# A change to a kernel

A Trainium2 kernel in Tile for eight cores. Each change is traced through the code before it is run; then its result is given, and at the end why.

## The inputs

From the reference program:

~~~python
kernel_name = 'mk_flamingo_gated_d1_seqx_r4_95759a'
_drawn_inputs = setup_float32
def setup_float32(seed: int=0):
    np.random.seed(seed)
    _w = jnp.asarray
    def _rec_inputs():
        import jax
        import jax.numpy as jnp
        _rk = jax.random.key(0)
        x = 7.22e-05 + 1 * jax.random.normal(jax.random.fold_in(_rk, 1), (16, 128, 512), jnp.float32)
        _lenS = 128 - jax.random.randint(jax.random.fold_in(_rk, 7), (16,), 0, max(1, 128 // 4) + 1, jnp.int32)
        _lenS2 = 128 - jax.random.randint(jax.random.fold_in(_rk, 8), (16,), 0, max(1, 128 // 4) + 1, jnp.int32)
        _ctx_2048P = jax.random.normal(jax.random.fold_in(_rk, 11), (16, 16, 512), jnp.float32)
        _ctx_2048c = jax.random.dirichlet(jax.random.fold_in(_rk, 511), 0.3 * jnp.ones((16,), jnp.float32), (16, 128))
        _ctx_2048t = jnp.einsum('bsk,bkd->bsd', _ctx_2048c, _ctx_2048P)
        _ctx_2048t = _ctx_2048t * jax.lax.rsqrt(jnp.mean(jnp.square(_ctx_2048t)) + 1e-12) * 0.953939
        ctx_2048 = 4.13588e-05 + 0.999923 * (_ctx_2048t + 0.3 * jax.random.normal(jax.random.fold_in(_rk, 611), (16, 128, 512), jnp.float32))
        _g = jax.random.normal(jax.random.fold_in(_rk, 9001), (2, 1), jnp.float32)
        _g = jnp.sign(_g) * jnp.maximum(jnp.abs(_g), 1.0) + (_g == 0) * 1.0
        g_xattn = _g[0]
        g_ffn = _g[1]
        return (x, ctx_2048, g_xattn, g_ffn)
    x, ctx_2048, g_xattn, g_ffn = _rec_inputs()
    def _L0_xattn_setup():
        import jax, jax.numpy as jnp
        import numpy as np
        N_HEAD = 8
        key = jax.random.key(0)
        k1, k2, k3 = jax.random.split(key, 3)
        b, d, m = (4, 256, 512)
        c, n = (256, 512)
        q = jax.random.normal(k1, (b, d, m), dtype=jnp.float32)
        k = jax.random.normal(k2, (d // d * b, d, n), dtype=jnp.float32).reshape(b, d, n)
        v = jax.random.normal(k3, (b, c, n), dtype=jnp.float32)
        return {'q': q, 'k': k, 'v': v}
    _L0_xattn_all = _L0_xattn_setup()
    _L0_xattn_in = {k: v for k, v in _L0_xattn_all.items() if k in ()}
    del _L0_xattn_all
    def _L0_ffn_setup():
        import jax, jax.numpy as jnp
        import numpy as np
        B, S, H, E = (4, 512, 512, 8)
        key = jax.random.key(0)
        k_x, k_wg, k_w, k_b = jax.random.split(key, 4)
        x = jax.random.normal(k_x, (B, S, H), dtype=jnp.float32)
        wg = jax.random.normal(k_wg, (H, E), dtype=jnp.float32) * (1.0 / np.sqrt(H))
        W = jax.random.normal(k_w, (E, H, H), dtype=jnp.float32) * (1.0 / np.sqrt(H))
        b = jax.random.normal(k_b, (E, H), dtype=jnp.float32) * 0.01
        return {'x': x, 'wg': wg, 'W': W, 'b': b}
    _L0_ffn_all = _L0_ffn_setup()
    _L0_ffn_in = {k: v for k, v in _L0_ffn_all.items() if k in ('wg', 'W', 'b')}
    del _L0_ffn_all
    return {'x': x, 'ctx_2048': ctx_2048, 'g_xattn': g_xattn, 'g_ffn': g_ffn, 'L0_ffn_wg': _L0_ffn_in['wg'], 'L0_ffn_W': _L0_ffn_in['W'], 'L0_ffn_b': _L0_ffn_in['b']}
def setup_float32(seed=0):
    import zlib
    import numpy as np
    out = dict(_drawn_inputs(seed))
    spreads = {}
    factors = {'L0_ffn_b': 8.0}
    for name, (base, spread) in spreads.items():
        noise = np.random.default_rng([zlib.crc32(name.encode()), seed]).standard_normal(out[name].shape)
        drawn = base * np.exp(spread * noise) if base else spread * noise
        out[name] = jnp.asarray(drawn.astype(out[name].dtype))
    for name, factor in factors.items():
        out[name] = (out[name] * factor).astype(out[name].dtype)
    return out
def setup_inputs():
    return {k: jnp.asarray(v).astype(jnp.bfloat16) for k, v in setup_float32(0).items()}
~~~

## The kernel

This version passes the check below.

~~~python
import concourse.bass as bass
from concourse import mybir
from concourse.masks import make_identity
ALU = mybir.AluOpType
ACTF = mybir.ActivationFunctionType
AX = mybir.AxisListType
BF = mybir.dt.bfloat16
F32 = mybir.dt.float32
U32 = mybir.dt.uint32
GROUPS = [list(range(8))]
SHARD = ("core_a", "core_b", "hbm")
def input_shard_spec():
    return {
        "x": (SHARD, None, None),
        "ctx_2048": (SHARD, None, None),
        "L0_ffn_W": (SHARD, None, None),
    }
def kernel(tc, ins, outs):
    nc = tc.nc
    x, ctx = ins["x"], ins["ctx_2048"]
    W, wg, bias = ins["L0_ffn_W"], ins["L0_ffn_wg"], ins["L0_ffn_b"]
    gx, gf = ins["g_xattn"], ins["g_ffn"]
    out = outs[0]
    V, G, S, T = nc.vector, nc.gpsimd, nc.scalar, nc.tensor
    with (
        tc.sbuf_pool(name="const", bufs=1) as cp,
        tc.sbuf_pool(name="work", bufs=2) as wp,
        tc.sbuf_pool(name="probs", bufs=3) as pp,
        tc.psum_pool(name="ps_s3", bufs=1) as ps3,
        tc.psum_pool(name="ps_s2", bufs=1) as ps2,
        tc.psum_pool(name="ps_a", bufs=1) as psa,
        tc.psum_pool(name="ps_o", bufs=1) as pso,
        tc.psum_pool(name="ps_x", bufs=1) as psx,
    ):
        x0 = [cp.tile([128, 512], BF, name=f"x0{b}") for b in range(2)]
        kk = [cp.tile([128, 512], BF, name=f"kk{b}") for b in range(2)]
        wsb = cp.tile([128, 4, 512], BF, name="wsb")
        wgs = cp.tile([128, 4, 8], BF, name="wgs")
        bsb = cp.tile([40, 512], BF, name="bsb")
        th_in = cp.tile([128, 2], BF, name="th_in")
        th = cp.tile([128, 2], F32, name="th")
        nc.sync.dma_start(out=x0[0][:], in_=x[0])
        S.dma_start(out=kk[0][:], in_=ctx[0])
        nc.sync.dma_start(out=wsb[:], in_=W[0].rearrange("(c p) h -> p c h", p=128))
        S.dma_start(out=x0[1][:], in_=x[1])
        S.dma_start(out=kk[1][:], in_=ctx[1])
        nc.sync.dma_start(out=wgs[:], in_=wg.rearrange("(c p) e -> p c e", p=128))
        nc.sync.dma_start(out=bsb[32:40, :], in_=bias[:, :])
        nc.sync.dma_start(out=th_in[:, 0:1], in_=gx[None, :].to_broadcast([128, 1]))
        xT = [cp.tile([128, 4, 128], BF, name=f"xT{b}") for b in range(2)]
        vT = [cp.tile([128, 4, 8, 17], BF, name=f"vT{b}") for b in range(2)]
        qh = [[cp.tile([128, 512], BF, name=f"qh{b}{p}") for p in range(2)] for b in range(2)]
        dummy = cp.tile([128, 1], F32, name="dummy")
        pidx = cp.tile([128, 1], mybir.dt.int32, name="pidx")
        par_i = cp.tile([128, 1], mybir.dt.int32, name="par_i")
        mpar = cp.tile([128, 2], F32, name="mpar")
        nhalf = cp.tile([128, 1], F32, name="nhalf")
        ident = cp.tile([128, 128], BF, name="ident")
        avg = cp.tile([128, 128], BF, name="avg")
        sel = cp.tile([8, 8, 128], BF, name="sel")
        iota8 = cp.tile([128, 8], F32, name="iota8")
        def consts():
            V.memset(dummy[:], 0.0)
            S.activation(dummy[:], dummy[:], ACTF.Exp)
            G.iota(pidx[:], pattern=[[0, 1]], base=0, channel_multiplier=1)
            G.memset(nhalf[:], -0.5)
            make_identity(nc, ident[:])
            for b in range(2):
                V.memset(vT[b][:, :, :, 16:17], 1.0)
            V.memset(avg[:], 1.0 / 512)
            V.tensor_scalar(par_i[:], pidx[:], 4, 1, ALU.logical_shift_right, ALU.bitwise_and)
            V.tensor_copy(mpar[:, 1:2], par_i[:])
            V.tensor_scalar(mpar[:, 0:1], mpar[:, 1:2], -1.0, 1.0, ALU.mult, ALU.add)
        def consts2():
            G.dma_start(out=th_in[:, 1:2], in_=gf[None, :].to_broadcast([128, 1]))
            G.iota(
                iota8[:], pattern=[[1, 8]], base=0, channel_multiplier=0, allow_small_or_imprecise_dtypes=True
            )
            G.memset(sel[:], 0.0)
            G.affine_select(
                out=sel[:], in_=sel[:], pattern=[[-1, 8], [0, 128]], compare_op=ALU.not_equal,
                fill=1.0, base=0, channel_multiplier=1,
            )
        def rstd_of(dst, var_ap, n):
            ve = wp.tile([128, 1], F32, name="ve")
            V.tensor_scalar(ve[:n], var_ap, 1e-5, None, ALU.add)
            G.tensor_tensor(dst, ve[:n], nhalf[:n], ALU.pow)
        stat = {}
        def prep(b):
            st = wp.tile([128, 6], F32, name="bnst")
            V.bn_stats(st[:], x0[b][:])
            ag = cp.tile([128, 2], F32, name=f"bnag{b}")
            V.bn_aggr(ag[:], st[:])
            rs = wp.tile([128, 1], F32, name="rs")
            rstd_of(rs[:], ag[:, 1:2], 128)
            rm = cp.tile([128, 2], F32, name=f"rm{b}")
            V.tensor_scalar(rm[:], mpar[:], rs[:], None, ALU.mult)
            stat[b] = (ag, rm)
        def prep_q(b, p):
            ag, rm = stat[b]
            V.tensor_scalar(qh[b][p][:], x0[b][:], ag[:, 0:1], rm[:, p : p + 1], ALU.subtract, ALU.mult)
        def tr_v(b):
            tv = psx.tile([128, 4, 128], BF, name="xx")
            for c in range(4):
                T.transpose(tv[:, c], kk[b][:, c * 128 : (c + 1) * 128], ident[:])
            V.tensor_copy(vT[b][:, :, :, 0:16], tv[:].rearrange("p c (h r) -> p c h r", h=8))
        def tr_x(b):
            tx = psx.tile([128, 4, 128], BF, name="xx")
            for c in range(4):
                T.transpose(tx[:, c], x0[b][:, c * 128 : (c + 1) * 128], ident[:])
            V.tensor_copy(xT[b][:], tx[:])
        wT = cp.tile([128, 4, 512], BF, name="wT")
        wall = cp.tile([128, 8, 2048], BF, name="wall")
        def w_tr(c):
            tw = psx.tile([128, 512], BF, name="xx")
            for o in range(4):
                T.transpose(tw[:, o * 128 : (o + 1) * 128], wsb[:, o, c * 128 : (c + 1) * 128], ident[:])
            V.tensor_copy(wT[:, c], tw[:])
        def w_gather():
            with tc.collective(replica_groups=GROUPS, shared_outs=[wall[:]], sems=1) as cc:
                inc = cc.remote_dma_broadcast_einops(
                    wall[:], wT[:].rearrange("p c o -> p (c o)"), remote_sem=cc.sems[0], repeat="R p f -> S p R f"
                )
                cc.wait_inc(cc.sems[0], inc, acquire=[wall[:]])
        items = [(2 * b + p, c, j) for b in range(2) for p in range(2) for c in range(4) for j in range(4)]
        units, i = [], 0
        while i < 64:
            n = 3 if len(units) % 2 == 0 else 2
            units.append(items[i : i + n])
            i += n
        acc = {}
        def qk_exp(u):
            its = units[u]
            n = 3 if u % 2 == 0 else 2
            sp = (ps3 if u % 2 == 0 else ps2).tile([128, n, 512], F32, name=f"s{n}")
            for k, (g, c, j) in enumerate(its):
                b, p = g // 2, g % 2
                T.matmul(
                    sp[:, k], lhsT=kk[b][32 * j : 32 * j + 32, c * 128 : (c + 1) * 128],
                    rhs=qh[b][p][32 * j : 32 * j + 32, :], start=True, stop=True,
                )
            pr = pp.tile([128, n, 512], BF, name=f"p{n}")
            S.activation(pr[:, : len(its)], sp[:, : len(its)], ACTF.Exp, scale=0.25)
            return pr
        def pv(pr, k, g, c, j):
            b, p = g // 2, g % 2
            if c == 0 and j == 0:
                acc[g] = psa.tile([128, 4, 4, 17], F32, name="acc")
            for mc in range(4):
                T.matmul(
                    acc[g][:, mc, j], lhsT=pr[:, k, mc * 128 : (mc + 1) * 128], rhs=vT[b][:, c, 2 * j + p],
                    start=(c == 0 and j == 0 and mc == 0), stop=(c == 3 and j == 3 and mc == 3),
                    skip_group_check=True,
                )
        def act_tiles(nm, dt):
            return [cp.tile([128, 4, 128], dt, name=f"{nm}{b}") for b in range(2)]
        x1T, x1b = act_tiles("x1T", F32), act_tiles("x1b", BF)
        xh, xl, sq = act_tiles("xh", BF), act_tiles("xl", BF), act_tiles("sq", BF)
        def part(t, p):
            return t[:].rearrange("p a (j q r) -> p q a j r", j=4, q=2)[:, p]
        def post_attn(g):
            b, p = g // 2, g % 2
            a = acc[g]
            rec = wp.tile([128, 4, 4], F32, name="rec")
            V.reciprocal(rec[:], a[:, :, :, 16])
            at = wp.tile([128, 4, 4, 16], F32, name="at")
            V.scalar_tensor_tensor(
                at[:].rearrange("p a j r -> p (a j) r"), a[:, :, :, 0:16].rearrange("p a j r -> p (a j) r"),
                th[:, 0:1], rec[:].rearrange("p a j -> p (a j)").unsqueeze(2).to_broadcast([128, 16, 16]),
                ALU.mult, ALU.mult,
            )
            V.tensor_tensor(part(x1T[b], p), at[:], part(xT[b], p), ALU.add)
            V.tensor_copy(part(x1b[b], p), part(x1T[b], p))
        def center(g):
            b, p = g // 2, g % 2
            m = psx.tile([128, 4, 16], F32, name="xx")
            for mc in range(4):
                T.matmul(m[:], lhsT=avg[:], rhs=part(x1b[b], p)[:, mc], start=mc == 0, stop=mc == 3)
            xc = wp.tile([128, 4, 4, 16], F32, name="xc")
            V.tensor_tensor(xc[:], part(x1T[b], p), m[:].unsqueeze(1).to_broadcast([128, 4, 4, 16]), ALU.subtract)
            V.tensor_copy(part(xh[b], p), xc[:])
            V.tensor_tensor(part(xl[b], p), xc[:], part(xh[b], p), ALU.subtract)
            V.tensor_tensor(part(sq[b], p), part(xh[b], p), part(xh[b], p), ALU.mult)
        def ffn(b):
            n = 128
            tail = b == 1
            center(2 * b + 1)
            yield 150, 1700, False
            lg = psx.tile([n, 9], F32, name="xx")
            for mc in range(4):
                T.matmul(lg[:, 0:8], lhsT=xh[b][:, mc], rhs=wgs[:, mc], start=mc == 0, stop=False, skip_group_check=True)
                T.matmul(lg[:, 0:8], lhsT=xl[b][:, mc], rhs=wgs[:, mc], start=False, stop=False, skip_group_check=True)
            for mc in range(4):
                T.matmul(lg[:, 8:9], lhsT=sq[b][:, mc], rhs=avg[:, 0:1], start=False, stop=mc == 3, skip_group_check=True)
            rs = wp.tile([n, 1], F32, name="rs2")
            rstd_of(rs[:], lg[:, 8:9], n)
            ls = wp.tile([n, 8], F32, name="ls")
            V.tensor_copy(ls[:], lg[:, 0:8])
            mx = wp.tile([n, 8], F32, name="mx")
            V.max(mx[:], ls[:])
            mi = wp.tile([n, 8], U32, name="mi")
            V.max_index(mi[:], mx[:], ls[:])
            mif = wp.tile([n, 1], F32, name="mif")
            V.tensor_copy(mif[:], mi[:, 0:1])
            nm = wp.tile([n, 1], F32, name="nm")
            V.tensor_scalar(nm[:], mx[:, 0:1], rs[:], -1.0, ALU.mult, ALU.mult)
            ex = wp.tile([n, 8], F32, name="ex")
            sm = wp.tile([n, 1], F32, name="sm")
            S.activation(ex[:], ls[:], ACTF.Exp, bias=nm[:], scale=rs[:], accum_out=sm[:])
            gt = wp.tile([n, 1], F32, name="gt")
            V.reciprocal(gt[:], sm[:])
            V.tensor_tensor(gt[:], gt[:], th[:n, 1:2], ALU.mult)
            cc = wp.tile([n, 40], BF, name="cc")
            V.memset(cc[:], 0.0)
            V.tensor_scalar(cc[:, 32:40], iota8[:n], mif[:], gt[:], ALU.is_equal, ALU.mult)
            V.tensor_scalar(cc[:, 0:8], cc[:, 32:40], rs[:], None, ALU.mult)
            yield 350, 2500, False
            ct = psx.tile([40, n], BF, name="xx")
            T.transpose(ct[:], cc[:], ident[:n, :n])
            cs = wp.tile([40, n], BF, name="cs")
            V.tensor_copy(cs[:], ct[:])
            yield 80, 400, False
            xm = wp.tile([128, 8, 4, n], BF, name="xm")
            for h in range(2):
                mp = psx.tile([128, 4, n], F32, name="xx")
                for e in range(4):
                    T.matmul(mp[:, e], lhsT=sel[:, h * 4 + e], rhs=cs[0:8], start=True, stop=True)
                ms = wp.tile([128, 4, n], BF, name="ms")
                if tail:
                    S.copy(ms[:], mp[:])
                else:
                    V.tensor_copy(ms[:], mp[:])
                for e in range(4):
                    V.tensor_tensor(
                        xm[:, h * 4 + e], xh[b][:],
                        ms[:, e].unsqueeze(1).to_broadcast([128, 4, n]), ALU.mult
                    )
                yield 500, 800, False
            ov = out.rearrange("(r b) t f -> b t r f", b=2)[b]
            pieces = [(0, 512)] if b == 0 else [(0, 256), (256, 512)]
            ys = []
            for lo, hi in pieces:
                f = hi - lo
                if not tail:
                    o = pso.tile([128, 512], F32, name="o")
                elif lo == 0:
                    o = ps2.tile([128, 2, 512], F32, name="s2")[:, 0, 0:f]
                else:
                    o = ps3.tile([128, 3, 512], F32, name="s3")[:, 0, 0:f]
                for mc in range(lo // 128, hi // 128):
                    T.matmul(
                        o[:, mc * 128 - lo : mc * 128 - lo + 128], lhsT=x1b[b][:, mc], rhs=ident[:],
                        start=mc == lo // 128, stop=False, skip_group_check=True,
                    )
                T.matmul(
                    o[:, 0:f], lhsT=cs[32:40], rhs=bsb[32:40, lo:hi],
                    start=False, stop=False, skip_group_check=True,
                )
                yield 600, 0, True
                for e in range(8):
                    for mc in range(4):
                        T.matmul(
                            o[:, 0:f], lhsT=xm[:, e, mc], rhs=wall[:, e, mc * 512 + lo : mc * 512 + hi],
                            start=False, stop=e == 7 and mc == 3, skip_group_check=True,
                        )
                        yield f * 0.52 + 16, 0, True
                y = cp.tile([128, f], BF, name=f"y{b}{lo}")
                if tail:
                    hf = f // 2
                    S.copy(y[:, 0:hf], o[:, 0:hf])
                    V.tensor_copy(y[:, hf:f], o[:, hf:f])
                else:
                    V.tensor_copy(y[:], o[:, 0:f])
                ys.append((y, lo, hi))
            evs = [cp.tile([128, 8, hi - lo], BF, name=f"ev{b}{lo}") for _, lo, hi in ys]
            with tc.collective(replica_groups=GROUPS, shared_outs=[ev[:] for ev in evs], sems=len(ys)) as cc2:
                incs = [
                    cc2.remote_dma_broadcast_einops(ev[:], y[:], remote_sem=sem, repeat="R p f -> S p R f")
                    for ev, (y, lo, hi), sem in zip(evs, ys, cc2.sems)
                ]
                for ev, (y, lo, hi), sem, inc in zip(evs, ys, cc2.sems, incs):
                    cc2.wait_inc(sem, inc, acquire=[ev[:]])
                    nc.sync.dma_start(out=ov[:, :, lo:hi], in_=ev[:])
            yield 0, 0, True
        class Task:
            def __init__(self, gen, ready):
                self.gen, self.ready, self.bulk = gen, ready, False
        back = []
        now = 0.0
        def run_back(budget):
            used = 0.0
            while True:
                for t in list(back):
                    if t.ready <= now + used and (not t.bulk or used < budget):
                        break
                else:
                    return used
                try:
                    cost, delay, t.bulk = next(t.gen)
                    used += cost
                    t.ready = now + used + delay
                except StopIteration:
                    back.remove(t)
        def once(fn, cost):
            fn()
            yield cost, 0, False
        PE, ACT, DVE, POOL = (
            mybir.EngineType.PE, mybir.EngineType.Activation, mybir.EngineType.DVE, mybir.EngineType.Pool,
        )
        nu = len(units)
        prs, pend = {}, []
        bulk_on = False
        with tc.manual_schedule(engines={PE, ACT, DVE, POOL}):
            consts()
            prep(0)
            prep_q(0, 0)
            tr_v(0)
            consts2()
            prs[0] = qk_exp(0)
            w_tr(0)
            prs[1] = qk_exp(1)
        with tc.manual_schedule(engines={PE, ACT}):
            back += [Task(once(lambda c=c: w_tr(c), 450), c * 1000) for c in range(1, 4)]
            back.append(Task(once(w_gather, 0), 4001))
            prep_q(0, 1)
            prep(1)
            back.append(Task(once(lambda: tr_x(0), 450), 5000))
            for p in range(2):
                prep_q(1, p)
            back.append(Task(once(lambda: tr_v(1), 450), 8000))
            back.append(Task(once(lambda: tr_x(1), 450), 10000))
            for u in range(nu + 3):
                t_exp, t_pe = 0.0, 0.0
                if u < nu:
                    t_exp = len(units[u]) * 427 + 50
                if u + 1 < nu and u + 1 not in prs:
                    prs[u + 1] = qk_exp(u + 1)
                    t_pe += 480 if bulk_on else 645
                if u == 4:
                    S.activation(th[:], th_in[:], ACTF.Tanh)
                if 1 <= u <= nu:
                    pend += [(prs[u - 1], k, it) for k, it in enumerate(units[u - 1])]
                hold = False
                while pend and not hold:
                    pr, k, it = pend.pop(0)
                    pv(pr, k, *it)
                    t_pe += 108
                    if it[1] == 3 and it[2] == 3:
                        post_attn(it[0])
                        hold = True
                        if it[0] % 2 == 0:
                            back.append(Task(once(lambda g=it[0]: center(g), 150), now + 2500))
                        else:
                            back.append(Task(ffn(it[0] // 2), now + 2200))
                bulk_on = any(t.bulk for t in back)
                bg = run_back(max(t_exp - t_pe, 500 if bulk_on else 0))
                now += max(t_exp, t_pe + bg)
            while back:
                if run_back(200) == 0:
                    now += 100
~~~

## The check

Each version is built for the chip and then run in the instruction-level simulator with its race detector on. The run must end, and the outputs must be finite and agree with the reference within bounds. A version can fail by a data race, a semaphore race, a deadlock, NaN or inf, wrong values, a read of memory that it has not written, or a refusal by the build. The simulator fills memory that was never written with NaN and refuses most reads of bytes that still belong to an earlier tile. Tile gives a tile its slot at its first write; tiles of one tag take their slots in the order in which the code first writes them, while other ready work may be reordered; a deadlock over slots is found when the kernel is built.

## Change 1, to the kernel above

~~~diff
--- before.py
+++ after.py
@@ -1,3 +1,4 @@
+import math
 import concourse.bass as bass
 from concourse import mybir
 from concourse.masks import make_identity
@@ -58,6 +59,7 @@
         ident = cp.tile([128, 128], BF, name="ident")
         avg = cp.tile([128, 128], BF, name="avg")
         sel = cp.tile([8, 8, 128], BF, name="sel")
+        ebase = cp.tile([128, 1], F32, name="ebase")
         iota8 = cp.tile([128, 8], F32, name="iota8")
         def consts():
             V.memset(dummy[:], 0.0)
@@ -68,11 +70,11 @@
             for b in range(2):
                 V.memset(vT[b][:, :, :, 16:17], 1.0)
             V.memset(avg[:], 1.0 / 512)
+            V.memset(ebase[:], math.e)
             V.tensor_scalar(par_i[:], pidx[:], 4, 1, ALU.logical_shift_right, ALU.bitwise_and)
             V.tensor_copy(mpar[:, 1:2], par_i[:])
             V.tensor_scalar(mpar[:, 0:1], mpar[:, 1:2], -1.0, 1.0, ALU.mult, ALU.add)
         def consts2():
-            G.dma_start(out=th_in[:, 1:2], in_=gf[None, :].to_broadcast([128, 1]))
             G.iota(
                 iota8[:], pattern=[[1, 8]], base=0, channel_multiplier=0, allow_small_or_imprecise_dtypes=True
             )
@@ -81,6 +83,7 @@
                 out=sel[:], in_=sel[:], pattern=[[-1, 8], [0, 128]], compare_op=ALU.not_equal,
                 fill=1.0, base=0, channel_multiplier=1,
             )
+            G.dma_start(out=th_in[:, 1:2], in_=gf[None, :].to_broadcast([128, 1]))
         def rstd_of(dst, var_ap, n):
             ve = wp.tile([128, 1], F32, name="ve")
             V.tensor_scalar(ve[:n], var_ap, 1e-5, None, ALU.add)
@@ -202,11 +205,17 @@
             V.max_index(mi[:], mx[:], ls[:])
             mif = wp.tile([n, 1], F32, name="mif")
             V.tensor_copy(mif[:], mi[:, 0:1])
-            nm = wp.tile([n, 1], F32, name="nm")
-            V.tensor_scalar(nm[:], mx[:, 0:1], rs[:], -1.0, ALU.mult, ALU.mult)
             ex = wp.tile([n, 8], F32, name="ex")
             sm = wp.tile([n, 1], F32, name="sm")
-            S.activation(ex[:], ls[:], ACTF.Exp, bias=nm[:], scale=rs[:], accum_out=sm[:])
+            if tail:
+                nm = wp.tile([n, 1], F32, name="nm")
+                V.tensor_scalar(nm[:], mx[:, 0:1], rs[:], -1.0, ALU.mult, ALU.mult)
+                S.activation(ex[:], ls[:], ACTF.Exp, bias=nm[:], scale=rs[:], accum_out=sm[:])
+            else:
+                df = wp.tile([n, 8], F32, name="df")
+                V.tensor_scalar(df[:], ls[:], mx[:, 0:1], rs[:], ALU.subtract, ALU.mult)
+                G.tensor_tensor(ex[:], ebase[:n].to_broadcast([n, 8]), df[:], ALU.pow)
+                V.reduce_sum(sm[:], ex[:], axis=AX.X)
             gt = wp.tile([n, 1], F32, name="gt")
             V.reciprocal(gt[:], sm[:])
             V.tensor_tensor(gt[:], gt[:], th[:n, 1:2], ALU.mult)
@@ -221,7 +230,7 @@
             V.tensor_copy(cs[:], ct[:])
             yield 80, 400, False
             xm = wp.tile([128, 8, 4, n], BF, name="xm")
-            for h in range(2):
+            def masks(h):
                 mp = psx.tile([128, 4, n], F32, name="xx")
                 for e in range(4):
                     T.matmul(mp[:, e], lhsT=sel[:, h * 4 + e], rhs=cs[0:8], start=True, stop=True)
@@ -232,12 +241,12 @@
                     V.tensor_copy(ms[:], mp[:])
                 for e in range(4):
                     V.tensor_tensor(
-                        xm[:, h * 4 + e], xh[b][:],
-                        ms[:, e].unsqueeze(1).to_broadcast([128, 4, n]), ALU.mult
+                        xm[:, h * 4 + e], xh[b][:], ms[:, e].unsqueeze(1).to_broadcast([128, 4, n]), ALU.mult
                     )
-                yield 500, 800, False
+            masks(0)
+            yield 400, 900, False
             ov = out.rearrange("(r b) t f -> b t r f", b=2)[b]
-            pieces = [(0, 512)] if b == 0 else [(0, 256), (256, 512)]
+            pieces = [(0, 512)] if b == 0 else [(0, 384), (384, 512)]
             ys = []
             for lo, hi in pieces:
                 f = hi - lo
@@ -253,10 +262,12 @@
                         start=mc == lo // 128, stop=False, skip_group_check=True,
                     )
                 T.matmul(
-                    o[:, 0:f], lhsT=cs[32:40], rhs=bsb[32:40, lo:hi],
-                    start=False, stop=False, skip_group_check=True,
+                    o[:, 0:f], lhsT=cs[32:40], rhs=bsb[32:40, lo:hi], start=False, stop=False, skip_group_check=True
                 )
-                yield 600, 0, True
+                if lo == 0:
+                    yield 700, 500, False
+                    masks(1)
+                    yield 400, 0, True
                 for e in range(8):
                     for mc in range(4):
                         T.matmul(
@@ -285,76 +296,103 @@
         class Task:
             def __init__(self, gen, ready):
                 self.gen, self.ready, self.bulk = gen, ready, False
-        back = []
-        now = 0.0
-        def run_back(budget):
-            used = 0.0
-            while True:
-                for t in list(back):
-                    if t.ready <= now + used and (not t.bulk or used < budget):
-                        break
-                else:
-                    return used
-                try:
-                    cost, delay, t.bulk = next(t.gen)
-                    used += cost
-                    t.ready = now + used + delay
-                except StopIteration:
-                    back.remove(t)
         def once(fn, cost):
             fn()
             yield cost, 0, False
+        back = []
+        def step_back(t, bulk_ok):
+            for task in list(back):
+                if task.ready > t or (task.bulk and not bulk_ok):
+                    continue
+                try:
+                    cost, delay, task.bulk = next(task.gen)
+                except StopIteration:
+                    back.remove(task)
+                    return 0.0
+                task.ready = t + cost + delay
+                return cost
+            return None
         PE, ACT, DVE, POOL = (
             mybir.EngineType.PE, mybir.EngineType.Activation, mybir.EngineType.DVE, mybir.EngineType.Pool,
         )
         nu = len(units)
-        prs, pend = {}, []
-        bulk_on = False
+        prs, pend, exp_end = {}, [], {}
+        state = {"pe": 0.0, "hold": 0.0}
+        def add(fn, cost, ready):
+            back.append(Task(once(fn, cost), ready))
+        def qk_step(u):
+            warm = any(t.bulk for t in back)
+            prs[u] = qk_exp(u)
+            state["pe"] += 480 if warm else 645
+            exp_end[u] = max(exp_end.get(u - 1, 0.0), state["pe"] + 200) + len(units[u]) * 427 + 50
+        def pv_step():
+            while pend:
+                pr, k, it = pend[0]
+                if it[1] == 0 and it[2] == 0 and state["pe"] < state["hold"]:
+                    break
+                pend.pop(0)
+                pv(pr, k, *it)
+                state["pe"] += 105
+                if it[1] == 3 and it[2] == 3:
+                    g = it[0]
+                    post_attn(g)
+                    state["hold"] = state["pe"] + 800
+                    if g % 2 == 0:
+                        add(lambda: center(g), 150, state["pe"] + (1700 if g == 0 else 6500))
+                    else:
+                        back.append(Task(ffn(g // 2), state["pe"] + 1700))
+        def fill(until, least):
+            n = 0
+            while back and (state["pe"] + 100 < until or n < least):
+                c = step_back(state["pe"], True)
+                if c is None:
+                    if least and not any(t.bulk for t in back):
+                        least = 0
+                    if state["pe"] + 100 >= until:
+                        break
+                    state["pe"] += 50
+                else:
+                    n += c > 0
+                    state["pe"] += c
+        def unit_step(u):
+            if u > 0:
+                bulk = any(t.bulk for t in back)
+                fill(exp_end.get(u - 1, exp_end[min(u - 1, nu - 1)]), 1 if bulk else 0)
+                state["pe"] = max(state["pe"], exp_end[u - 1] + 150 if u <= nu else 0)
+            if u + 1 < nu:
+                qk_step(u + 1)
+            if u == 4:
+                S.activation(th[:], th_in[:], ACTF.Tanh)
+            if 1 <= u <= nu:
+                pend.extend((prs[u - 1], k, it) for k, it in enumerate(units[u - 1]))
+            pv_step()
+        def late_prep():
+            prep(1)
+            for p in range(2):
+                prep_q(1, p)
         with tc.manual_schedule(engines={PE, ACT, DVE, POOL}):
             consts()
             prep(0)
             prep_q(0, 0)
             tr_v(0)
+            qk_step(0)
+            unit_step(0)
             consts2()
-            prs[0] = qk_exp(0)
-            w_tr(0)
-            prs[1] = qk_exp(1)
+            for c in range(4):
+                add(lambda c=c: w_tr(c), 430, 0 if c == 0 else 1000 + 900 * c)
+            add(lambda: (prep_q(0, 1), late_prep()), 0, 1500)
+            add(lambda: tr_x(0), 430, 4500)
+            for u in range(1, 5):
+                unit_step(u)
         with tc.manual_schedule(engines={PE, ACT}):
-            back += [Task(once(lambda c=c: w_tr(c), 450), c * 1000) for c in range(1, 4)]
-            back.append(Task(once(w_gather, 0), 4001))
-            prep_q(0, 1)
-            prep(1)
-            back.append(Task(once(lambda: tr_x(0), 450), 5000))
-            for p in range(2):
-                prep_q(1, p)
-            back.append(Task(once(lambda: tr_v(1), 450), 8000))
-            back.append(Task(once(lambda: tr_x(1), 450), 10000))
-            for u in range(nu + 3):
-                t_exp, t_pe = 0.0, 0.0
-                if u < nu:
-                    t_exp = len(units[u]) * 427 + 50
-                if u + 1 < nu and u + 1 not in prs:
-                    prs[u + 1] = qk_exp(u + 1)
-                    t_pe += 480 if bulk_on else 645
-                if u == 4:
-                    S.activation(th[:], th_in[:], ACTF.Tanh)
-                if 1 <= u <= nu:
-                    pend += [(prs[u - 1], k, it) for k, it in enumerate(units[u - 1])]
-                hold = False
-                while pend and not hold:
-                    pr, k, it = pend.pop(0)
-                    pv(pr, k, *it)
-                    t_pe += 108
-                    if it[1] == 3 and it[2] == 3:
-                        post_attn(it[0])
-                        hold = True
-                        if it[0] % 2 == 0:
-                            back.append(Task(once(lambda g=it[0]: center(g), 150), now + 2500))
-                        else:
-                            back.append(Task(ffn(it[0] // 2), now + 2200))
-                bulk_on = any(t.bulk for t in back)
-                bg = run_back(max(t_exp - t_pe, 500 if bulk_on else 0))
-                now += max(t_exp, t_pe + bg)
+            w_gather()
+            add(lambda: tr_v(1), 430, 8000)
+            add(lambda: tr_x(1), 430, 10000)
+            for u in range(5, nu + 1):
+                unit_step(u)
+            while pend:
+                state["pe"] = max(state["pe"], state["hold"])
+                pv_step()
             while back:
-                if run_back(200) == 0:
-                    now += 100
+                c = step_back(state["pe"], True)
+                state["pe"] += 50 if c is None else c
~~~

### Trace

1. The diff, hunk by hunk.
 - `import math`.
 - New const tile `ebase` [128,1] F32, filled by `V.memset(ebase[:], math.e)`.
 - The `gf` DMA moves to the end of `consts2`.
 - `ffn`: for the non-tail batch the Exp becomes `df`, a GpSimd `pow` and `V.reduce_sum`; `nm` stays for the tail.
 - The mask loop becomes `masks(h)`; `masks(1)` runs after the first piece's bias matmul. Tags `xx` and `ms`, tile `xm`.
 - Tail pieces become (0,384) and (384,512), in tags `s2` and `s3`; `y`, `ev` and the collective's semaphores follow `pieces`.
 - The scheduler is rewritten: `step_back`, `fill`, `unit_step`, and `add` with ready times. `w_tr(0..3)`, `prep_q(0,1)`, `late_prep` and `tr_x(0)` become tasks; `w_gather()` is a direct call after the first block.

2. Softmax on GpSimd. Does `G.tensor_tensor(ex[:], ebase[:n].to_broadcast([n, 8]), df[:], ALU.pow)` touch PSUM, which the Trainium skill's PSUM page bars to GpSimd? `ebase` comes from `cp`, while `ex` and `df` come from `wp`: all SBUF. `ebase` is written in `consts()`, `df` one line earlier. `df = (ls - max)*rs` is at most 0, so the powers lie in (0,1] and the sum is at least 1. `sm` is written by `reduce_sum` before `V.reciprocal`. This closes.

3. The moved `gf` DMA. Does `th_in[:, 1:2]` still precede the Tanh? `consts2()` is called after `unit_step(0)`, and `S.activation(th[:], th_in[:], ...)` is traced in `unit_step(4)`. The writer comes first in the code and Tile adds the wait. Closed.

4. Pieces and masks. Piece (0,384): mc 0..2, writing columns 0..383 of one bank (1536 bytes). Piece (384,512): mc 3 writes columns 0..127. `masks(1)` fills `xm[:, 4..7]` before the e loop reads them, since the `lo == 0` branch precedes that loop and the second piece finds `xm` complete. `mp` sits in tag `xx`, a different tile from `o`, so its `start=True` clears no bits of the open group. PSUM banks: s3 3, s2 2, acc 1, o 1, xx 1, total 8, unchanged.

5. Scheduler by hand; which tasks have run when the first block ends? `qk_step(0)`: no bulk task, pe = 645, exp_end[0] = 845 + 1331 = 2176. `unit_step(0)` calls `qk_step(1)`: pe = 1290, exp_end[1] = 2176 + 904 = 3080. The tasks then get ready times: w_tr(0) 0, w_tr(1) 1900, w_tr(2) 2800, w_tr(3) 3700, late prep 1500, tr_x(0) 4500.

6. `unit_step(1)`: `fill(2176, 0)`. At 1290 w_tr(0) runs, pe = 1720. A second call removes it at cost 0. Late prep is ready (1500) and runs at cost 0, then is removed. Nothing is ready at 1720, so pe steps by 50 to 1920, where w_tr(1) runs: pe = 2350. The loop ends. The max with 2326 keeps 2350. `qk_step(2)`: 2995, exp_end[2] = 3195 + 1331 = 4526. Three `pv`: 3310.

7. `unit_step(2)`: `fill(3080, 0)` finds 3410 past 3080 and `n < 0` false, so nothing runs. `qk_step(3)`: 3955, exp_end[3] = 4526 + 904 = 5430. Two `pv`: 4165.

8. `unit_step(3)`: `fill(4526, 0)`: 4265 < 4526. The finished w_tr(1) is removed at cost 0, then w_tr(2) runs, pe = 4595, and 4695 ends the loop. pe = max(4595, 4676) = 4676. `qk_step(4)`: 5321, exp_end[4] = 5521 + 1331 = 6852. Three `pv`: 5636.

9. `unit_step(4)`: `fill(5430, 0)`: 5736 is past 5430, nothing runs. `qk_step(5)`: 6281. Two `pv`: 6491. `range(1, 5)` ends. w_tr(0), w_tr(1) and w_tr(2) have been issued; w_tr(3) and tr_x(0) are still in `back`.

10. Next line: `w_gather()`. It sends `wT[:].rearrange("p c o -> p (c o)")`, all four chunks, to every core. The only writer of chunk 3 is `V.tensor_copy(wT[:, c], tw[:])` inside w_tr(3). Could any other line write `wT[:, 3]` earlier? No; `wT` has no memset and no other writer. Could Tile's scheduling put the later copy before the broadcast? Dependencies follow traced order, so the copy in w_tr(3) is a write after the read and must wait for it. Before the change the gather was a task ready at 4001, queued behind w_tr(1..3), so it could not be picked before them; that ordering went with the removed lines.

11. When does w_tr(3) come? In `unit_step(5)`: `fill(6852, 0)` with pe 6491 removes w_tr(2), then runs w_tr(3): after the gather. So 512 bf16 columns per partition of `wT`, 1024 bytes, are read unwritten on each core, and `wall[:, e, 1536:2048]` takes them into the final matmuls.

12. Other moved producers. `qh[0][1]` and `qh[1][*]` are written in step 6; item 16 sits in unit 6, issued in `unit_step(5)`, so that holds. `xT[0]` is needed at the `post_attn(0)` of item 15, also in unit 6, whose `pv` runs in `unit_step(7)`. exp_end[6] is 9178 and pe stands near 8817, so the `fill` there issues tr_x(0) (ready 4500) first. Sound.

13. Weighing: the unwritten chunk of `wT` depends on Python arithmetic alone, so it is met on every schedule and on all eight cores. The simulator's fill there is NaN, which could also be seen downstream in the outputs, but the read of unwritten memory by the broadcast comes first. No race or deadlock was found ahead of it. The forecast is a failure by reading memory that was never written.

Verdict before the run: it reads memory that it has not written, or goes out of bounds (chance of passing: 4 in 100).

### Result

The version read memory that it had not written, or went out of bounds.

~~~text
concourse.bass_interp.WorkerFailure: Worker process crashed during simulation: 3 (exit code 1)
Worker 3 raised RuntimeError: Attempt to read data for sbuf tensor wT_153 (id: 33) accessed memory that's partially uninitialized
~~~

## Trying a fix

Step 10, with step 11's placement, found this: on worker 3 the message's `wT_153` is `wT`, partially uninitialized because the broadcast in `w_gather` precedes `w_tr(3)`. The repair requeues the gather behind all four `w_tr` tasks, with its old ready time 4001.

~~~diff
--- before.py
+++ after.py
@@ -386,5 +386,5 @@
                 unit_step(u)
         with tc.manual_schedule(engines={PE, ACT}):
-            w_gather()
+            add(w_gather, 0, 4001)
             add(lambda: tr_v(1), 430, 8000)
             add(lambda: tr_x(1), 430, 10000)
~~~

`step_back` scans in list order, and `w_tr(3)`, ready at 3700, stands ahead of the gather at 4001. The gather then falls in `unit_step(9)`, ahead of `ffn(0)`, so `wall` is traced before its readers. Its cost 0 moves no value of `state["pe"]`, so the other tasks keep their order. The remaining risk is a fault in `ffn` or in the second collective that the early crash hid. Chance of passing: 88 in 100.

The patched version passed the check.

The pass confirms that with `add(w_gather, 0, 4001)` the broadcast finds all of `wT` written and that the check finds no second fault behind the first; the patched version was not run on a chip. It cures the fault and takes back only the direct call. By recount the gather moves behind `w_tr(3)` and `tr_x(0)` into `unit_step(9)`, which gives up its early place. Its order still rests on list position and ready times.

## Why change 1 failed

The rule, from code and message: a read gets the bytes written earlier in trace order, and a copy traced later can only be made to wait for that read. The original called `w_tr(0)` directly and queued `w_gather` at 4001 behind `w_tr(1)` to `w_tr(3)` in one list.

A chip would be harmed too: every core would send stale SBUF bytes as 512 of the 2048 columns (not run).

The trace in hindsight. One phrase of step 1 is wrong, though nothing rests on it: `w_tr(1)` to `w_tr(3)` and `tr_x(0)` do not become tasks, since they were queued tasks before the change. Steps 10 and 11 decided it and hold. The recount gives the clocks of steps 5 to 9 again, and 9178 for unit 6 in step 12.

The result settles that the read of `wT` is reported before any NaN downstream, as step 13 ranked it. The patched version keeps the GpSimd `pow`, the (0,384) and (384,512) pieces and the split `masks`, and it passes, which supports the closings of steps 2 and 4.

To carry over. When a producer is a queued task released by a simulated clock while its consumer is, or becomes, a direct call, step that clock by hand to the call and list which producers have been issued; Tile does not make a read wait for a write traced after it.
